# A change to a kernel

A Trainium2 kernel in raw Bass. Each change is traced through the code before it is run; then its result is given, and at the end why.

## The inputs

From the reference program:

~~~python
kernel_name = 'mk_flamingo_gated_d1_seqx_r4_3ae2ac'
~~~

The reference program's inputs, by name, type and shape:

~~~text
x: float32 [8, 512, 256]
ctx_1024: float32 [8, 512, 256]
g_xattn: float32 [1]
g_ffn: float32 [1]
L0_xattn_Wq: float32 [256, 256]
L0_xattn_bq: float32 [256]
L0_xattn_Wk: float32 [256, 256]
L0_xattn_bk: float32 [256]
L0_xattn_Wv: float32 [256, 256]
L0_xattn_bv: float32 [256]
L0_xattn_Wo: float32 [256, 256]
L0_xattn_bo: float32 [256]
L0_ffn_clip_x: float32 [1]
L0_ffn_clip_down: float32 [1]
L0_ffn_w_gate: float32 [704, 256]
L0_ffn_w_up: float32 [704, 256]
L0_ffn_w_down: float32 [256, 704]
~~~

## The kernel

This version passes the check below. Parts that the changes do not touch are left out, as marked.

~~~python
from contextlib import ExitStack
import concourse.bass as bass
from concourse import mybir
F32 = mybir.dt.float32
BF16 = mybir.dt.bfloat16
I16 = mybir.dt.int16
ALU = mybir.AluOpType
ACT = mybir.ActivationFunctionType
AX = mybir.AxisListType
RMAX = bass.bass_isa.ReduceOp.max
P = 128
B, S, D, H = 8, 512, 256, 16
DK = D // H
NC = S // P
DC = D // P
CT = B * P
BANK = 512
I = 704
IC = (I + P - 1) // P
IL = I - (IC - 1) * P
EPS = 1e-5
QMAX = 127.0
MAGIC = 12582912.0
LOWEST = -3.0e38
K_WRITTEN = (0, 1, 2)
Q_WRITTEN = (0, 3, 6)
# ... lines 27 to 31 left out
def row_copies(is_q, c):
    return [(is_q, c, *rows) for rows in (K_COPIED, Q_COPIED)[is_q]]
# ... lines 34 to 36 left out
def copy_rows(sp, k_stack, q_stack, what, k_copied, q_copied):
    is_q, c, dst, src = what
    stack, done = (q_stack, q_copied[c]) if is_q else (k_stack, k_copied[c])
    rows = stack[c].rearrange("h (r d) x -> h r (d x)", d=DK)
    sp.dma_start(rows[:, slice(*dst), :], rows[:, slice(*src), :]).then_inc(done, 16)
def bcast_rows(vec, n):
    return vec.rearrange("(a n) -> a n", a=1).to_broadcast([P, n])
# ... lines 44 to 48 left out
def spin(nc, count, out, weights, moving):
    for _ in range(count):
        nc.tensor.matmul(out, weights, moving, start=True, stop=True)
class Chain:
    def __init__(self, eng, sem):
        self.eng, self.sem, self.n = eng, sem, 0
    def __call__(self, ins):
        self.n += 1
        ins.then_inc(self.sem, 1)
        self.eng.wait_ge(self.sem, self.n)
KRING = 4
PARTS = 3
NT = NC * B
TB = 4
GB = 3
HALF = P // 2
# ... lines 65 to 68 left out
def load_pair(sp, p, k_stack, q_stack, even, odd, both, loaded):
    def rows(tile, stack, h, plan):
# ... lines 71 to 75 left out
    if even is not None:
        rows(even[0:HALF], k_stack, 2 * p, K_MAX_ROWS)
    if both is not None:
        for j in range(2):
            rows(both[j * HALF:(j + 1) * HALF], q_stack, 2 * p + j, Q_MAX_ROWS)
    if odd is not None:
        rows(odd[HALF:P], k_stack, 2 * p + 1, K_MAX_ROWS)
def prepare(nc, sem, x, ctx_in, wq, bq, wk, bk, wv, bv, wg, wu, wd, k_stack, q_stack, keep):
    wT, wd_T, w_scale, wd_row = keep["wT"], keep["wd_T"], keep["w_scale"], keep["wd_row"]
# ... lines 85 to 88 left out
    with ExitStack() as es:
        def sb(name, shape, dt=F32):
            return es.enter_context(nc.sbuf_tensor(name, shape, dt))
# ... lines 92 to 97 left out
        wq_s = sb("wq_s", [P, DC, D])
        wk_s = sb("wk_s", [P, DC, D])
        wv_s = sb("wv_s", [P, DC, D])
        bv_s = sb("bv_s", [P, D])
        rest = sb("rest", [P, UB, BANK])
        parts = sb("parts", [P, GB, 3, CT], BF16)
        wrow = sb("wrow", [P, 2 * IC, D])
        wrq = sb("wrq", [P, 2 * IC, D], BF16)
        wq_p = sb("wq_p", [P, DC, D])
        wk_p = sb("wk_p", [P, DC, D])
# ... lines 108 to 118 left out
        psT = es.enter_context(nc.psum_tensor("psT", [P, 2, BANK], F32))
        psP = es.enter_context(nc.psum_tensor("psP", [P, PSLOTS, BANK], F32))
        psV = es.enter_context(nc.psum_tensor("psV", [P, 2, BANK], F32))
        s = {n: sem(n) for n in (
# ... lines 123 to 126 left out
        x_loaded = [sem(f"x_loaded{i}") for i in range(2)]
        c_loaded = [sem(f"c_loaded{i}") for i in range(2)]
# ... lines 129 to 161 left out
        with nc.Block() as block:
            @block.sync
            def _(sp):
# ... lines 165 to 177 left out
                sp.dma_start(bv_s[:], bcast_rows(bv, D)).then_inc(s["v_w_loaded"], 16)
                load_ctx(1)
                load_x(1)
                for i, w in enumerate((wg, wu)):
                    sp.dma_start(wrow[:, i * IC:i * IC + IC - 1, :],
                                 w[0:(IC - 1) * P, :].rearrange("(c p) n -> p c n", p=P)).then_inc(s["ffn_w_loaded"], 16)
                    for half in range(2):
                        sp.dma_start(wrow[half * IL:(half + 1) * IL, i * IC + IC - 1, :], w[(IC - 1) * P:I, :]
                                     ).then_inc(s["ffn_w_loaded"], 16)
                sp.dma_start(drow, wd.rearrange("(c p) n -> p c n", p=P)).then_inc(s["ffn_w_loaded"], 16)
                for c in range(NC):
# ... lines 189 to 192 left out
                    for g in range(GROUPS):
# ... lines 194 to 203 left out
                        stack, written = ((k_stack, K_WRITTEN), (q_stack, Q_WRITTEN))[m]
                        h0 = dc * (H // DC)
                        for part, r in enumerate(written):
                            sp.dma_start(stack[c, h0:h0 + H // DC, r * DK:(r + 1) * DK, :].rearrange("h d x -> d h x"),
                                         parts[:, u % GB, part, :]).then_inc(stacked[u % GB], 16)
# ... lines 209 to 211 left out
            def _(pool):
# ... lines 213 to 217 left out
                for u in range(NC * UN):
                    g, n = u // 2, u % 2
                    col = slice(n * BANK, (n + 1) * BANK)
# ... lines 221 to 225 left out
                pool.memset(keep["k_first"][HALF:P], 0.0).then_inc(s["k_zeroed"], 1)
# ... lines 227 to 230 left out
            def _(pe):
# ... lines 232 to 252 left out
                def project(c, i):
# ... lines 254 to 263 left out
                    for kc in range(DC):
                        last = nc.tensor.matmul(psP[:, u % PSLOTS, :], w_p[:, kc, dc * P:(dc + 1) * P],
                                                aT[:, kc, n * BANK:(n + 1) * BANK],
                                                start=kc == 0, stop=kc == DC - 1)
                    last.then_inc(s["projected"], 1)
                def project_v(v):
# ... lines 270 to 274 left out
                    for j in range(2):
                        b = 2 * b2 + j
                        for kc in range(DC):
                            last = nc.tensor.matmul(psV[:, v % 2, j * D:(j + 1) * D],
# ... lines 279 to 281 left out
                def turn_weights(t):
# ... lines 283 to 289 left out
                    for dc in range(DC):
# ... lines 291 to 296 left out
                        else:
                            for half in range(2):
                                last = nc.tensor.transpose(turned[half * IL:(half + 1) * IL], drq[:, dc, i:i + IL],
# ... lines 300 to 326 left out
            def _(act):
# ... lines 328 to 330 left out
                def copy_ctx(k):
# ... lines 332 to 336 left out
                    nc.scalar.activation(cT[:, c % 2, w // 2, (w % 2) * BANK:(w % 2 + 1) * BANK],
                                         psT[:, k % 2, :], ACT.Copy).then_inc(s["c_copied"], 1)
                def store_weights(t):
                    act.wait_ge(s["w_turned"], t + 1)
                    if t < 2 * IC:
                        nc.scalar.activation(
                            wT[:, t // IC, :, (t % IC) * P:(t % IC + 1) * P],
                            psT[:, t % 2, :].bitcast(BF16)[:, 0:2 * P].rearrange("p (c n) -> p c n", n=P),
                            ACT.Copy).then_inc(s["w_stored"], 1)
                    else:
                        nc.scalar.activation(wd_T[:, t - 2 * IC, :], psT[:, t % 2, :].bitcast(BF16)[:, 0:D],
                                             ACT.Copy).then_inc(s["w_stored"], 1)
                def second_part(u):
                    g, n = u // 2, u % 2
                    act.wait_ge(s["rest_ready"], u + 1)
                    nc.scalar.activation(parts[:, g % GB, 1, n * BANK:(n + 1) * BANK], rest[:, u % UB, :],
                                         ACT.Copy).then_inc(s["part2_ready"], 1)
                act.wait_ge(s["ones_set"], 1)
                nc.scalar.activation(warm[:], ones[:, 0:B], ACT.Sqrt).then_inc(s["warmed"], 1)
                def permute(w_p, w_s, loaded):
                    act.wait_ge(s[loaded], 16)
                    nc.scalar.activation(w_p[:].rearrange("p c (e d h) -> p (c e) d h", e=DC, d=DK),
                                         w_s[:].rearrange("p c (e h d) -> p (c e) d h", e=DC, d=DK),
                                         ACT.Copy).then_inc(s["w_permuted"], 1)
# ... lines 361 to 365 left out
                for c in range(NC):
                    for i in range(UN):
# ... lines 368 to 374 left out
                        nc.scalar.activation(parts[:, g % GB, 0, n * BANK:(n + 1) * BANK], psP[:, u % PSLOTS, :],
# ... lines 376 to 392 left out
                nc.scalar.activation(wd_row[:], psT[:, 0, 0:D], ACT.Copy).then_inc(s["w_stored"], 1)
            @block.vector
            def _(dve):
                step = Chain(dve, s["chain"])
                def variance(c):
# ... lines 398 to 401 left out
                    step(last)
                    for b in range(B):
                        last = nc.vector.bn_aggr(mv[:, b, :], stats[:, b, :])
                    step(last)
                    nc.vector.tensor_scalar(ve[:], mv[:, :, 1], EPS, None, ALU.add).then_inc(s["var_ready"], 1)
                def normalise(c):
                    xc = xb[:, c % 2]
                    dve.wait_ge(s["root_ready"], c + 1)
                    step(nc.vector.reciprocal(rstd[:], root[:]))
                    step(nc.vector.tensor_tensor(tmp[:], rstd[:], rstd[:], ALU.mult))
                    step(nc.vector.tensor_tensor(tmp[:], tmp[:], ve[:], ALU.mult))
                    step(nc.vector.tensor_scalar(tmp[:], tmp[:], -0.5, 1.5, ALU.mult, ALU.add))
                    step(nc.vector.tensor_tensor(rstd[:], rstd[:], tmp[:], ALU.mult))
                    for b in range(B):
                        last = nc.vector.tensor_scalar(xc[:, b, :], xc[:, b, :], mv[:, b, 0:1], rstd[:, b:b + 1],
                                                       ALU.subtract, ALU.mult)
                    last.then_inc(s["xn_ready"], 1)
                def copy_x(k):
# ... lines 420 to 423 left out
                    nc.vector.tensor_copy(xT[:, c % 2, w // 2, (w % 2) * BANK:(w % 2 + 1) * BANK],
                                          psT[:, k % 2, :]).then_inc(s["x_copied"], 1)
                def store_v(v):
# ... lines 427 to 430 left out
                    for j in range(2):
                        last = nc.vector.tensor_tensor(
                            vpad[:, c, 2 * b2 + j, :].rearrange("p (r e d) -> p r e d", e=3, d=DK)[:, :, 0:3:2, :],
                            psV[:, v % 2, j * D:(j + 1) * D].rearrange("p (r e d) -> p r e d", e=2, d=DK),
                            bv_s[:].rearrange("p (r e d) -> p r e d", e=2, d=DK), ALU.add)
                    last.then_inc(s["v_stored"], 1)
                def weight_steps():
# ... lines 438 to 445 left out
                    for src, _, at, rows, n in regions:
                        last = nc.vector.tensor_reduce(w_max[0:rows, at:at + n], src, AX.X, ALU.max,
# ... lines 448 to 450 left out
                    wstep(nc.vector.tensor_scalar(w_scale[:], w_max[:], 1.0 / QMAX, None, ALU.mult))
                    wstep(nc.vector.reciprocal(w_inv[:], w_scale[:]))
                    for src, _, at, rows, n in regions:
                        for j in range(n):
                            last = nc.vector.tensor_scalar(src[:, j, :], src[:, j, :], w_inv[0:rows, at + j:at + j + 1],
                                                           MAGIC, ALU.mult, ALU.add)
# ... lines 457 to 460 left out
                    for src, dst, at, rows, n in regions:
# ... lines 462 to 465 left out
                    for dc in range(DC):
                        last = nc.vector.tensor_scalar(diag[:, dc, :], ident[:],
                                                       w_scale[:, 2 * IC + dc:2 * IC + dc + 1], None, ALU.mult)
# ... lines 469 to 473 left out
                for c in range(NC):
                    for i in range(UN):
# ... lines 476 to 481 left out
                        nc.vector.scalar_tensor_tensor(
                            out=rest[:, u % UB, :], in0=psP[:, u % PSLOTS, :], scalar=(bk_s, bq_s)[m][:, dc:dc + 1],
                            in1=parts[:, g % GB, 0, n * BANK:(n + 1) * BANK], op0=ALU.add, op1=ALU.subtract
# ... lines 485 to 494 left out
                        for _ in range(weight_pieces(c, i)):
                            next(pieces, None)
                for _ in pieces:
# ... lines 498 to 500 left out
def maxima(nc, sem, k_stack, q_stack, keep):
# ... lines 502 to 505 left out
    RING = 2
    COPIED = NC - 1
    COUPLES = H // 2
    with ExitStack() as es:
        def head_tile(name):
            return es.enter_context(nc.sbuf_tensor(name, [P, NC, CT], BF16))
# ... lines 512 to 518 left out
        even_loaded, odd_loaded = ([sem(f"{n}{i}") for i in range(2)] for n in ("even_loaded", "odd_loaded"))
        scored, copied, direct, updated, tiles_zeroed, folded = (
            sem(n) for n in ("max_scored", "max_copied", "max_direct", "max_updated", "tiles_zeroed", "max_folded"))
        with nc.Block() as block:
            @block.sync
            def _(sp):
# ... lines 525 to 544 left out
            def _(pe):
# ... lines 546 to 569 left out
            def _(pool):
                zeros = (k_odd[0], slice(0, HALF)), (k_even[1], slice(HALF, P)), (k_odd[1], slice(0, HALF))
                for n, (tile, rows) in enumerate(zeros):
                    if n:
                        pool.wait_ge(tiles_zeroed, n)
                    pool.memset(tile[rows], 0.0).then_inc(tiles_zeroed, 1)
            @block.scalar
            def _(act):
                for g in range(H * GROUPS):
                    if g > RING:
                        act.wait_ge(updated, g - RING)
                    for kc in range(COPIED):
                        act.wait_ge(scored, g * NC + (kc + 1))
                        dst = copies[:, g % RING, kc, :] if g else high[:, kc, :]
                        nc.scalar.activation(dst, ps[:, kc, :], ACT.Copy).then_inc(copied, 1)
                nc.scalar.activation(spare[:], keep["zero_w"][:, 0:1], ACT.Exp)
            @block.vector
            def _(dve):
# ... lines 588 to 603 left out
def store_sums(sp, rows_out, out_s, stored, some=range(B)):
    for b in some:
        rows = slice(32 * (b % (B // 2)), 32 * (b % (B // 2) + 1))
        sp.dma_start(rows_out[:, :, b, :].rearrange("a (r p) q -> p (a r) q", p=32),
                     out_s[rows, :].rearrange("p (r b q) -> p r b q", b=2, q=P)[:, :, b // (B // 2), :]).then_inc(stored, 16)
def attend(nc, sem, k_stack, q_stack, out_parts, ffn_small, x_first, x_rest, keep):
# ... lines 610 to 618 left out
    RING = 12
    BLOCKS = 2 * B
# ... lines 621 to 650 left out
    with ExitStack() as es:
        def sb(name, shape, dt=F32):
            return es.enter_context(nc.sbuf_tensor(name, shape, dt))
        e = sb("e", [P, RING, QP, BLOCKS, 2])
        partial = sb("partial", [P, QP, len(GROUPS) + 1, 2])
        summed = sb("summed", [P, P])
# ... lines 657 to 659 left out
        banks.append(es.enter_context(nc.psum_tensor("acc_last", [P, BANK], F32))[:])
        acc, ps, recip_v = banks[0:2] + banks[-2:], banks[2:2 + SCORES], banks[2 + SCORES]
        (scored, exped, sum_done, recip_ready, recip_copied, pool_scaled, dve_scaled, multiplied,
         gathered, shift_set, bo_loaded, bo_split) = (sem(n) for n in ("scored", "exped", "sum_done", "recip_ready",
# ... lines 664 to 667 left out
        def by_pairs(vec, n):
            return vec.rearrange("p (q a i) -> p q a i", a=1, i=2).to_broadcast([P, QP, n, 2])
        with nc.Block() as block:
            @block.sync
            def _(sp):
# ... lines 673 to 701 left out
                sp.dma_start(out_s[:, 0:D], bcast_rows(bo, D)).then_inc(bo_loaded, 16)
# ... lines 703 to 707 left out
                for j, g in enumerate(scalars):
# ... lines 709 to 718 left out
            def _(pe):
                def scores(qc, i, half):
                    kc, h = i // H, i % H
                    n = qc * (2 * STEPS) + 2 * i + half
                    bank = ps[n % SCORES]
                    if half == 0:
# ... lines 725 to 731 left out
                    else:
                        nc.tensor.matmul(bank[:], minus[:], shift_at(qc, kc).to_broadcast([P, HB, P]),
                                         start=True, stop=False, skip_group_check=True)
                    for j in range(HB):
                        b = half * HB + j
# ... lines 737 to 754 left out
                def clear(j):
                    nc.tensor.matmul(acc[j][:], zero_w[:],
                                     zero_w[:, 0:1].to_broadcast([P, BANK]), start=True, stop=False,
                                     skip_group_check=True)
                def chunk(qc, first):
                    for j in range(CHUNK):
                        for half in range(4):
                            scores(qc, 2 * j + half // 2, half % 2)
# ... lines 763 to 777 left out
                for n, p in enumerate(range(ALL_PAIRS - LAG, ALL_PAIRS)):
# ... lines 779 to 784 left out
            def _(act):
                def gather(qc, j):
                    act.wait_ge(multiplied, (qc + 1) * CHUNK - PAIRS + BANK_PAIRS * (j + 1))
                    part = slice(j * BANK, (j + 1) * BANK)
                    nc.scalar.activation(out_s[:, part], acc[j][:], ACT.Copy).then_inc(gathered, 1)
                def chunk(qc, first):
                    for j in range(CHUNK):
# ... lines 792 to 794 left out
                        for half in range(4):
                            n = 4 * p + half
                            act.wait_ge(scored, n + 1)
                            nc.scalar.activation(
                                e_at(p, half * HB, (half + 1) * HB).rearrange("p q z i -> p z q i"),
                                ps[n % SCORES][:].rearrange("p (z q i) -> p z q i", z=HB, i=2),
                                ACT.Exp, scale=DK ** -0.5).then_inc(exped, 1)
                            if preset(n + SCORES - 1):
                                act.wait_ge(exped, n)
                                nc.scalar.activation(ps[(n - 1) % SCORES][:].rearrange("p (b q) -> p b q", q=P),
                                                     shift_at((p + 1) // CHUNK, (p + 1) % CHUNK // PAIRS).to_broadcast([P, HB, P]),
                                                     ACT.Copy, scale=-1.0).then_inc(shift_set, 1)
# ... lines 807 to 820 left out
            def _(pool):
                def split_bias():
                    step = Chain(pool, bo_split)
                    left, parts = out_s[:, 0:D], keep["bo_parts"]
                    mid, low = slice(32, 64), slice(64, 96)
                    pool.wait_ge(bo_loaded, 16)
                    step(nc.gpsimd.tensor_copy(parts[:], left[0:96]))
                    nc.gpsimd.tensor_tensor(left[mid], left[mid], parts[mid], ALU.subtract)
                    step(nc.gpsimd.tensor_tensor(left[low], left[low], parts[low], ALU.subtract))
                    nc.gpsimd.tensor_copy(parts[mid], left[mid])
                    step(nc.gpsimd.tensor_copy(parts[low], left[low]))
                    step(nc.gpsimd.tensor_tensor(left[low], left[low], parts[low], ALU.subtract))
                    step(nc.gpsimd.tensor_copy(parts[low], left[low]))
                pool.memset(keep["ones_w"][:], 1.0 / 32).then_inc(keep["ones_set"], 1)
                split_bias()
                for p in range(ALL_PAIRS):
# ... lines 837 to 840 left out
                    part = e_at(p, 0, share)
                    nc.gpsimd.tensor_tensor(part, part, by_pairs(recip[:, r % 2, :], share), ALU.mult
                                            ).then_inc(pool_scaled, 1)
            @block.vector
            def _(dve):
                def scale(p):
# ... lines 847 to 850 left out
                    part = e_at(p, share, BLOCKS)
                    nc.vector.tensor_tensor(part, part, by_pairs(recip_v[:, (r % 2) * P:(r % 2 + 1) * P], BLOCKS - share),
                                            ALU.mult).then_inc(dve_scaled, 1)
# ... lines 854 to 858 left out
                def invert(r, n):
                    done = groups_before(r + 1) + r
                    dve.wait_ge(sum_done, done)
                    nc.vector.tensor_reduce(summed[:].rearrange("p (q i) -> p q i", i=2),
# ... lines 863 to 867 left out
                    nc.vector.reciprocal(recip[:, r % 2, :], summed[:]).then_inc(recip_ready, 1)
# ... lines 869 to 871 left out
                for r in range(NC * NC):
                    for k, (p, n) in enumerate(groups(r)):
                        if r:
                            if k == 0:
                                dve.wait_ge(sum_done, groups_before(r) + r)
                            if p % PAIRS < PAIRS - 1:
                                for i in range(n):
                                    scale(p + i - PAIRS)
                                if p % PAIRS + n == PAIRS - 1:
                                    scale(p + n - PAIRS)
                        add_up(p, n, k)
                    invert(r, len(list(groups(r))))
                for p in range(ALL_PAIRS - PAIRS, ALL_PAIRS):
                    scale(p)
def project_item(nc, n, bank, keep):
    ones_w, bo_parts, oT, wo_s = keep["ones_w"], keep["bo_parts"], keep["oT"], keep["wo_s"]
    c, b2 = n // (B // 2), n % (B // 2)
    nc.tensor.matmul(bank[:], ones_w[:], bo_parts[:].rearrange("p (a d) -> p a d", a=1).to_broadcast([PARTS * 32, 2, D]),
                     start=True, stop=False, skip_group_check=True)
    for j in range(2):
        b = 2 * b2 + j
        for m in range(DC):
            last = nc.tensor.matmul(bank[:, j * D:(j + 1) * D], oT[:, c, m, b * P:(b + 1) * P], wo_s[:, m, :],
                                    start=False, stop=m == DC - 1, skip_group_check=True)
    last.then_inc(keep["y_ready"], 1)
def ffn(nc, sem, x, out_parts, out, keep):
    wd_T, w_scale, wd_row = keep["wd_T"], keep["w_scale"], keep["wd_row"]
    gates, oT, hs = keep["gates"], keep["oT"], keep["hs"]
    o_v = out.rearrange("b (c p) d -> c p b d", p=P)
    NB = NT // TB
    PAIRS = B // 2
    PAIR_ITEMS = 2 * IC - 1
    ITEMS = NB // 2 * PAIR_ITEMS
    def first_item(n):
        return n // 2 * PAIR_ITEMS + (n % 2) * (IC - 1)
    def items_of(n):
        return range(first_item(n), first_item(n + 1))
    def tile_of(k):
        i = k % PAIR_ITEMS
        return i if i < IC - 1 else IC - 1 if i == IC - 1 else i - IC
    def readers_end(n):
        return n // 2 * PAIR_ITEMS + (PAIR_ITEMS if n % 2 else IC)
    with ExitStack() as es:
        def sb(name, shape, dt=F32):
            return es.enter_context(nc.sbuf_tensor(name, shape, dt))
# ... lines 917 to 919 left out
        tanh_g = sb("tanh_g", [P, 2])
        clip = sb("clip", [P, 2])
        x2 = sb("x2", [P, NT, D])
        xn = sb("xn", [P, NT, D])
        xmax = sb("xmax", [P, NB])
        amax = sb("amax", [P, 4])
        x_scale = sb("x_scale", [P, 3])
        h_scale = sb("h_scale", [P, 3])
        hmax = sb("hmax", [P, NB // 2 * PAIR_ITEMS // 2])
        gscale = sb("gscale", [P, 2 * IC])
        row = sb("row", [P, D])
        s = {n: sem("f_" + n) for n in (
            "exp_ready", "tanh_ready", "y_scaled", "x2_ready", "shift_ready",
            "xn_ready", "var_ready", "root_ready", "xmax_ready", "xmax_all", "rounded", "xn_turned",
            "xqT_ready", "gu_ready", "sil_ready", "u_ready", "h_dve", "h_pool", "hmax_ready", "hmax_turned", "top_ready", "ones_row_set", "id_f", "hmax_all", "h_rounded",
            "hq_ready", "down_ready", "down_used", "sum_ready", "chain1", "chain2")}
        x_loaded = keep["x_loaded"]
        written = sem("f_written")
        turning, psX = keep["turning"], keep["psX"]
        def turn(pe, n, m):
            if n >= NB:
# ... lines 941 to 943 left out
            for k in range(TB):
                last = nc.tensor.transpose(psX[:, m, k * P:(k + 1) * P], xn[:, n * TB + k, m * P:(m + 1) * P], ident_f[:])
            last.then_inc(s["xn_turned"], 1)
        with keep["projecting"] as e1:
            def sb1(name, shape, dt=F32):
                return e1.enter_context(nc.sbuf_tensor(name, shape, dt))
# ... lines 950 to 957 left out
            psS = e1.enter_context(nc.psum_tensor("psS", [P, 4, BANK // 4], F32))
            ve, tmp, newton = psS[:, 0, 0:NT], psS[:, 1, 0:NT], psS[:, 2, 0:NT]
            with nc.Block() as block:
                @block.sync
                def _(sp):
# ... lines 963 to 969 left out
                def _(pool):
                    add_identity(pool, ident_f[:], 1.0, s["id_f"])
                    for n in range(NT // 2):
                        c = n // PAIRS
                        t = slice(2 * n, 2 * n + 2)
# ... lines 975 to 977 left out
                        b = slice(2 * n - c * B, 2 * n - c * B + 2)
                        given = keep["x_rest"][:, c - 1, b, :] if c else keep["x_first"][:, b, :]
                        nc.gpsimd.tensor_tensor(x2[:, t, :], xn[:, t, :], given, ALU.add).then_inc(s["x2_ready"], 1)
# ... lines 981 to 983 left out
                def _(pe):
# ... lines 985 to 998 left out
                    spin(nc, 3, psY[:, 0, :], wT[:, 0, 0, 0:P], wT[:, 0, 0, 0:BANK])
                @block.scalar
                def _(act):
                    act.wait_ge(keep["small_loaded"], 16 * 5)
                    nc.scalar.activation(tanh_g[:], gates[:, 0:2], ACT.Tanh).then_inc(s["tanh_ready"], 1)
                    nc.scalar.activation(minus_exp[:], gates[:, 2:4], ACT.Exp, scale=-1.0).then_inc(s["exp_ready"], 1)
                    act.wait_ge(s["tanh_ready"], 1)
                    def scaled(n):
                        act.wait_ge(keep["y_ready"], n + 1)
                        nc.scalar.activation(xn[:, 2 * n:2 * n + 2, :],
                                             psY[:, n % SLOTS, :].rearrange("p (a d) -> p a d", a=2), ACT.Copy,
                                             scale=tanh_g[:, 0:1]).then_inc(s["y_scaled"], 1)
                    def root_of(c):
                        act.wait_ge(s["var_ready"], c + 1)
                        t = slice(c * B, (c + 1) * B)
                        nc.scalar.activation(root[:, t], ve[:, t], ACT.Sqrt).then_inc(s["root_ready"], 1)
                    def normal(n):
                        act.wait_ge(s["shift_ready"], n // 2 + 1)
                        for k in range(n * TB, (n + 1) * TB):
                            ins = nc.scalar.activation(xn[:, k, :], x2[:, k, :], ACT.Identity, scale=rstd[:, k:k + 1],
                                                       bias=nbias[:, k:k + 1])
                        ins.then_inc(s["xn_ready"], 1)
                    for c in range(NC):
                        for b2 in range(PAIRS):
                            scaled(c * PAIRS + b2)
# ... lines 1024 to 1030 left out
                    normal(NB - 2)
                    nc.scalar.activation(spare[:], tanh_g[:, 0:1], ACT.Silu)
                @block.vector
                def _(dve):
                    step = Chain(dve, s["chain1"])
                    def statistics(n):
# ... lines 1037 to 1039 left out
                        step(ins)
                    def variance(c):
                        for t in range(c * B, (c + 1) * B):
                            ins = nc.vector.bn_aggr(mv[:, t, :], stats[:, t, :])
                        step(ins)
                        t = slice(c * B, (c + 1) * B)
                        nc.vector.tensor_scalar(ve[:, t], mv[:, t, 1], EPS, None, ALU.add).then_inc(s["var_ready"], 1)
                    def scale_and_shift(c):
                        t = slice(c * B, (c + 1) * B)
                        dve.wait_ge(s["root_ready"], c + 1)
                        step(nc.vector.reciprocal(rstd[:, t], root[:, t]))
                        step(nc.vector.tensor_tensor(tmp[:, t], ve[:, t], rstd[:, t], ALU.mult))
                        step(nc.vector.scalar_tensor_tensor(out=tmp[:, t], in0=tmp[:, t], scalar=-0.5, in1=rstd[:, t],
                                                            op0=ALU.mult, op1=ALU.mult))
                        step(nc.vector.scalar_tensor_tensor(out=newton[:, t], in0=tmp[:, t], scalar=1.5, in1=rstd[:, t],
                                                            op0=ALU.add, op1=ALU.mult))
                        nc.vector.tensor_copy(rstd[:, t], newton[:, t])
                        nc.vector.scalar_tensor_tensor(out=nbias[:, t], in0=mv[:, t, 0], scalar=-1.0, in1=newton[:, t],
                                                       op0=ALU.mult, op1=ALU.mult).then_inc(s["shift_ready"], 1)
                    def maximum(n):
                        if n < NB - 1:
                            dve.wait_ge(s["xn_ready"], n + 1)
                        return nc.vector.tensor_reduce(xmax[:, n:n + 1], xn[:, n * TB:(n + 1) * TB, :], AX.XY, ALU.max,
                                                       apply_absolute_value=True)
                    for c in range(NC):
# ... lines 1065 to 1069 left out
                        if c == NC - 1:
                            dve.wait_ge(s["exp_ready"], 1)
                            step(nc.vector.tensor_scalar(clip[:], minus_exp[:], 1.0, None, ALU.add))
                            step(nc.vector.reciprocal(clip[:], clip[:]))
                            scale_and_shift(c)
                        if c:
                            step(maximum(2 * c - 2))
                            step(maximum(2 * c - 1))
                    for k in range((NB - 1) * TB, NT):
                        ins = nc.vector.tensor_scalar(xn[:, k, :], x2[:, k, :], mv[:, k, 0:1], rstd[:, k:k + 1],
                                                      ALU.subtract, ALU.mult)
                    step(ins)
                    step(maximum(NB - 1))
                    step(maximum(NB - 2))
                    nc.vector.tensor_reduce(amax[:, 0:1], xmax[:], AX.X, ALU.max).then_inc(s["xmax_ready"], 1)
                    dve.wait_ge(s["xmax_all"], 1)
                    step(nc.vector.tensor_tensor(x_scale[:, 0:1], clip[:, 0:1], amax[:, 1:2], ALU.mult))
                    step(nc.vector.tensor_scalar(x_scale[:, 1:2], x_scale[:, 0:1], 1.0 / QMAX, None, ALU.mult))
                    step(nc.vector.reciprocal(x_scale[:, 2:3], x_scale[:, 1:2]))
                    step(nc.vector.tensor_scalar(gscale[:], w_scale[:, 0:2 * IC], x_scale[:, 1:2], None, ALU.mult))
        GB, UB, SB = 2, 4, 6
        POOL_I = (1, 3, 5, 7, 9)
        with ExitStack() as e2:
            xi = e2.enter_context(nc.sbuf_tensor("xi", [P, 2, DC, BANK], I16))
            xqT = e2.enter_context(nc.sbuf_tensor("xqT", [P, 2, DC, BANK], BF16))
            sil = e2.enter_context(nc.sbuf_tensor("sil", [P, SB, BANK], F32))
            up = e2.enter_context(nc.sbuf_tensor("up", [P, 2, BANK], F32))
            ones_row = e2.enter_context(nc.sbuf_tensor("ones_row", [1, P], F32))
            top = e2.enter_context(nc.sbuf_tensor("top", [1, 1], F32))
            psG = e2.enter_context(nc.psum_tensor("psG", [P, GB, BANK], F32))
# ... lines 1100 to 1106 stand in the diff
            def wait_product(eng, k):
                dve_n, pool_n = counts(k + 1)
                eng.wait_ge(s["h_dve"], dve_n)
                if pool_n:
                    eng.wait_ge(s["h_pool"], pool_n)
            def wait_up(pe, k):
                if by_pool(k):
                    pe.wait_ge(s["u_ready"], counts(k + 1)[1])
                else:
                    pe.wait_ge(s["h_dve"], counts(k + 1)[0])
            with nc.Block() as block:
                @block.scalar
                def _(act):
                    def rounds(n, m):
                        if n >= NB:
                            return
                        if n >= 2 and m == 0:
                            act.wait_ge(s["xqT_ready"], n - 1)
                        act.wait_ge(s["xn_turned"], DC * n + m + 1)
                        nc.scalar.activation(xi[:, n % 2, m], psX[:, m], ACT.Copy, scale=x_scale[:, 2:3]
                                             ).then_inc(s["rounded"], 1)
                    rounds(0, 0)
                    rounds(0, 1)
                    for n in range(NB):
                        for i, k in enumerate(items_of(n)):
# ... lines 1132 to 1135 left out
                            nc.scalar.activation(sil[:, k % SB, :], psG[:, k % GB, :], ACT.Silu,
                                                 scale=gscale[:, j:j + 1]).then_inc(s["sil_ready"], 1)
                            if by_pool(k):
# ... lines 1139 to 1141 left out
                                nc.scalar.activation(up[:, m % 2, :], psU[:, k % UB, :], ACT.Copy,
                                                     scale=gscale[:, IC + j:IC + j + 1]).then_inc(s["u_ready"], 1)
# ... lines 1144 to 1158 left out
                def _(dve):
                    def integers(n):
# ... lines 1161 to 1163 left out
                        nc.vector.tensor_scalar(xqT[:, n % 2], xi[:, n % 2], -QMAX - 1.0, QMAX, ALU.max, ALU.min
                                                ).then_inc(s["xqT_ready"], 1)
                    def part_max(part):
                        wait_product(dve, 2 * part + 1)
                        return nc.vector.tensor_reduce(hmax[:, part:part + 1], hs[:, 2 * part:2 * part + 2], AX.XY, ALU.max,
                                                       apply_absolute_value=True)
                    step = Chain(dve, s["chain2"])
                    integers(0)
                    for n in range(NB):
                        for i, k in enumerate(items_of(n)):
                            j = tile_of(k)
                            if not by_pool(k):
                                dve.wait_ge(s["sil_ready"], k + 1)
                                nc.vector.scalar_tensor_tensor(
                                    out=hs[:, k, :], in0=psU[:, k % UB, :],
                                    scalar=gscale[:, IC + j:IC + j + 1], in1=sil[:, k % SB, :],
                                    op0=ALU.mult, op1=ALU.mult).then_inc(s["h_dve"], 1)
                            if i == (2 if n else 4) and n + 1 < NB:
                                integers(n + 1)
                            if k % 2 and k > 1:
                                part_max(k // 2 - 1)
                    step(part_max(ITEMS // 2 - 1))
                    nc.vector.tensor_reduce(amax[:, 2:3], hmax[:], AX.X, ALU.max).then_inc(s["hmax_ready"], 1)
                    dve.wait_ge(s["hmax_turned"], 1)
                    nc.vector.tensor_reduce(top[:], turned_max[0:1, 0:P], AX.X, ALU.max).then_inc(s["top_ready"], 1)
                    dve.wait_ge(s["hmax_all"], 1)
# ... lines 1190 to 1196 stand in the diff
                    for k in range(ITEMS):
                        if by_pool(k):
                            m = counts(k)[1]
                            pool.wait_ge(s["u_ready"], m + 1)
                            nc.gpsimd.tensor_tensor(hs[:, k, :], up[:, m % 2, :], sil[:, k % SB, :],
                                                    ALU.mult).then_inc(s["h_pool"], 1)
                @block.tensor
                def _(pe):
                    spin(nc, 4, psG[:, 1, :], wT[:, 0, 0, 0:P], wT[:, 0, 0, 0:BANK])
                    for n in range(NB):
                        pe.wait_ge(s["xqT_ready"], n + 1)
                        for i, k in enumerate(items_of(n)):
                            if n == 0 and i in (1, 2):
                                turn(pe, 1, i - 1)
                            elif n == 0 and i == 4:
                                turn(pe, 2, 0)
                            elif n == 1 and i == 0:
                                turn(pe, 2, 1)
                            elif n == 1 and i in (2, 4):
                                turn(pe, 3, i // 4)
                            elif n > 1 and i in (1, 3):
                                turn(pe, n + 2, i // 3)
                            j = tile_of(k)
                            if k >= GB:
                                pe.wait_ge(s["sil_ready"], k - GB + 1)
                            for w, dst, slot in ((0, psG, k % GB), (1, psU, k % UB)):
                                if w == 1 and k >= UB:
                                    wait_up(pe, k - UB)
                                for half in range(2 if j == IC - 1 else 1):
                                    rows = slice(half * IL, (half + 1) * IL) if j == IC - 1 else slice(0, P)
                                    for m in range(DC):
                                        last = nc.tensor.matmul(
                                            dst[rows, slot, :], wT[:, w, m, j * P + rows.start:j * P + rows.stop],
                                            xqT[:, half if j == IC - 1 else n % 2, m, :], start=m == 0, stop=m == DC - 1)
                            last.then_inc(s["gu_ready"], 1)
                    pe.wait_ge(s["rounded"], DC * NB)
                    spin(nc, 12, psX[:, 1, :], wT[:, 0, 0, 0:P], wT[:, 0, 0, 0:BANK])
                    pe.wait_ge(s["ones_row_set"], 1)
                    pe.wait_ge(s["hmax_ready"], 1)
                    nc.tensor.matmul(turned_max[0:1, 0:P], amax[:, 2:3], ident_f[:], start=True, stop=True
                                     ).then_inc(s["hmax_turned"], 1)
                    pe.wait_ge(s["top_ready"], 1)
                    nc.tensor.matmul(spread_max[:, 0:1], ones_row[:], top[:], start=True, stop=True
                                     ).then_inc(s["hmax_all"], 1)
        turning.close()
        with ExitStack() as e3:
            RING = 2 * PAIR_ITEMS
            hq = e3.enter_context(nc.sbuf_tensor("hq", [P, RING, BANK], BF16))
            hi = e3.enter_context(nc.sbuf_tensor("hi", [P, PAIR_ITEMS, BANK], I16))
            def halves(n):
                a, z = readers_end(n - 1) if n else 0, readers_end(n)
# ... lines 1248 to 1260 stand in the diff
                @block.vector
                def _(dve):
                    def clipped(a, z, conversions):
                        dve.wait_ge(s["h_rounded"], conversions)
# ... lines 1265 to 1307 stand in the diff
                                                 wd_T[:, j, :], start=j == 0, stop=False)
                            rows = slice(n % 2 * IL, (n % 2 + 1) * IL)
# ... lines 1310 to 1325 stand in the diff
    keep_wT = nc.dram_tensor("keep_wT", [P, 2, DC, IC * P], BF16, kind="Internal").ap()
    out_parts = nc.dram_tensor("out_parts", [NC, D, B, P], F32, kind="Internal").ap()
    with ExitStack() as ctx:
        def sem(name):
            return ctx.enter_context(nc.semaphore(name))
        def sb(name, shape, dt):
            return ctx.enter_context(nc.sbuf_tensor(name, shape, dt))
        V_LEN = (H // 2) * 3 * DK
        sizes = (("qs", H * CT // 2), ("vpad", NC * B * V_LEN), ("ks", KRING * CT // 2), ("out_s", 4 * BANK))
        arena = sb("arena", [P, NT // TB * IC * BANK], F32)
        at, piece = 0, {}
        for name, size in sizes:
            piece[name] = arena[:, at:at + size]
            at += size
        assert at <= NT // TB * IC * BANK
        tokens = piece["qs"].rearrange("p (m i b d) -> p m i b d", m=2, i=2, d=D)
        keep = {
            "wd_T": sb("wd_T", [P, IC, D], BF16),
            "w_scale": sb("w_scale", [P, 2 * IC + DC], F32),
            "wd_row": sb("wd_row", [P, D], F32),
            "wo_s": sb("wo_s", [P, DC, D], F32),
            "bo_parts": sb("bo_parts", [PARTS * 32, D], BF16),
            "gates": sb("gates", [P, 4], F32),
            "ones_w": sb("ones_w", [PARTS * 32, P], BF16),
            "ones_set": sem("ones_w_set"),
            "y_ready": sem("y_ready"),
# ... lines 1352 to 1355 left out
            "xb": tokens[:, 0], "cb": tokens[:, 1],
# ... lines 1357 to 1359 left out
            "k_first": piece["qs"][:, 0:B * D].bitcast(BF16).rearrange("p (c x) -> p c x", c=NC),
            "q_first": piece["qs"][:, 2 * B * D:3 * B * D].bitcast(BF16).rearrange("p (c x) -> p c x", c=NC),
            "hs": arena[:].rearrange("p (k x) -> p k x", x=BANK),
            "k_loaded": [sem(f"k_loaded{i}") for i in range(KRING)],
            "q_loaded": [sem(f"q_loaded{h}") for h in range(H)],
            "o_loaded": [sem(f"o_loaded{c}") for c in range(NC)],
            "small_loaded": sem("small_loaded"),
            "wT_dram": keep_wT,
            "x_rest": piece["vpad"][:, 0:(NC - 1) * B * D].rearrange("p (c b d) -> p c b d", c=NC - 1, d=D),
            "x_first": piece["ks"].rearrange("p (b d) -> p b d", d=D),
            "x_loaded": [sem(f"x_again{c}") for c in range(NC)],
            "stored": sem("stored"),
        }
        with ExitStack() as att:
# ... lines 1374 to 1376 left out
            keep["stacked"] = [sem(f"stacked{i}") for i in range(GB)]
            keep["first_loaded"] = sem("first_loaded")
            keep["k_copied"] = [sem(f"k_copied{c}") for c in range(NC)]
            keep["q_copied"] = [sem(f"q_copied{c}") for c in range(NC)]
            keep["wT_saved"], keep["wT_loaded"] = sem("wT_saved"), sem("wT_loaded")
            turned_weights = ExitStack()
            keep["wT"] = turned_weights.enter_context(nc.sbuf_tensor("wT", [P, 2, DC, IC * P], BF16))
            prepare(nc, sem, x, ctx_in, wq, bq, wk, bk, wv, bv, wg, wu, wd, k_stack, q_stack, keep)
            maxima(nc, sem, k_stack, q_stack, keep)
            turned_weights.close()
            keep["turning"], keep["projecting"] = ExitStack(), ExitStack()
            keep["psX"] = keep["turning"].enter_context(nc.psum_tensor("psX", [P, DC, BANK], F32))
            keep["psY"] = keep["projecting"].enter_context(nc.psum_tensor("psY", [P, SCORES + 2, BANK], F32))
            attend(nc, sem, k_stack, q_stack, out_parts, (wo, bo, g_x, g_f, clip_x, clip_d),
                   x[:, 0:P, :].rearrange("b p d -> p b d"), x[:, P:S, :].rearrange("b (c p) d -> c p b d", p=P), keep)
        ffn(nc, sem, x, out_parts, out, keep)
# ... lines 1393 to 1395 left out
def kernel(**inputs):
# ... lines 1397 to 1406 left out
    out = nc.dram_tensor("out_dram", (B, S, D), F32, kind="ExternalOutput").ap()
# ... lines 1408 to 1410 left out
~~~

## The check

Each version is built for the chip and then run in the instruction-level simulator with its race detector on. The run must end, and the outputs must be finite and agree with the reference within bounds. A version can fail by a data race, a semaphore race, a deadlock, NaN or inf, wrong values, a read of memory that it has not written, or a refusal by the build. The simulator fills memory that was never written with NaN and refuses most reads of bytes that still belong to an earlier tile.

## Change 1, to the kernel above

~~~diff
--- before.py
+++ after.py
@@ -1100,7 +1100,7 @@
             psU = e2.enter_context(nc.psum_tensor("psU", [P, UB, BANK], F32))
             turned_max, spread_max = (psX[:, i, :] for i in range(2))
             def by_pool(k):
-                return k % PAIR_ITEMS in POOL_I
+                return k % PAIR_ITEMS in POOL_I and k != ITEMS - 2
             def counts(k):
                 pool_n = sum(by_pool(i) for i in range(k))
                 return k - pool_n, pool_n
@@ -1190,7 +1190,6 @@
                     step(nc.vector.tensor_tensor(h_scale[:, 0:1], clip[:, 1:2], spread_max[:, 0:1], ALU.mult))
                     step(nc.vector.tensor_scalar(h_scale[:, 1:2], h_scale[:, 0:1], 1.0 / QMAX, None, ALU.mult))
                     step(nc.vector.reciprocal(h_scale[:, 2:3], h_scale[:, 1:2]))
-                    step(nc.vector.tensor_scalar(row[:], wd_row[:], h_scale[:, 1:2], tanh_g[:, 1:2], ALU.mult, ALU.mult))
                 @block.gpsimd
                 def _(pool):
                     pool.memset(ones_row[:], 1.0).then_inc(s["ones_row_set"], 1)
@@ -1248,13 +1247,20 @@
                 return ((a, a + IC // 2), (a + IC // 2, z))
             def in_ring(a, z, size):
                 return slice(a % size, a % size + z - a)
+            def tokens(t):
+                return slice(t * P, (t + 1) * P)
+            ENDS = ((0, 2), (2, 3), (3, 4))
+            row_ready = sem("f_row_ready")
             psD = e3.enter_context(nc.psum_tensor("psD", [P, 4, 2 * BANK], F32))
             with nc.Block() as block:
                 @block.scalar
                 def _(act):
-                    for n in range(NB):
+                    for t in range(TB):
+                        nc.scalar.activation(hi[:, 0:IC, tokens(t)], hs[:, 0:IC, tokens(t)], ACT.Copy,
+                                             scale=h_scale[:, 2:3]).then_inc(s["h_rounded"], 1)
+                    for n in range(1, NB):
                         if n >= 2:
-                            act.wait_ge(s["hq_ready"], n - 1)
+                            act.wait_ge(s["hq_ready"], TB + n - 2)
                         for a, z in halves(n):
                             nc.scalar.activation(hi[:, in_ring(a, z, PAIR_ITEMS)], hs[:, a:z], ACT.Copy,
                                                  scale=h_scale[:, 2:3]).then_inc(s["h_rounded"], 1)
@@ -1265,43 +1271,49 @@
                         return nc.vector.tensor_scalar(hq[:, in_ring(a, z, RING)], hi[:, in_ring(a, z, PAIR_ITEMS)], -QMAX - 1.0, QMAX,
                                                        ALU.max, ALU.min)
                     HALF = TB // 2
-                    def scaled(n, half):
-                        if half == 0:
-                            dve.wait_ge(s["down_ready"], n + 1)
-                        t = slice(n * TB + HALF * half, n * TB + HALF * (half + 1))
+                    def scaled(n, part, t0, t1):
+                        if part == 0 or n == NB - 1:
+                            dve.wait_ge(s["down_ready"], n + part + 1 if n == NB - 1 else n + 1)
+                        t = slice(n * TB + t0, n * TB + t1)
                         nc.vector.tensor_tensor(
-                            xn[:, t, :], psD[:, n % 4, half * BANK:(half + 1) * BANK].rearrange("p (t d) -> p t d", d=D),
-                            row[:].rearrange("p (a d) -> p a d", a=1).to_broadcast([P, HALF, D]), ALU.mult
+                            xn[:, t, :], psD[:, n % 4, t0 * D:t1 * D].rearrange("p (t d) -> p t d", d=D),
+                            row[:].rearrange("p (a d) -> p a d", a=1).to_broadcast([P, t1 - t0, D]), ALU.mult
                         ).then_inc(s["down_used"], 1)
-                    def summed(n, half):
-                        dve.wait_ge(s["down_used"], 2 * n + half + 1)
-                        t = slice(n * TB + HALF * half, n * TB + HALF * (half + 1))
+                    def summed(n, part, t0, t1):
+                        dve.wait_ge(s["down_used"], 2 * n + part + 1)
+                        t = slice(n * TB + t0, n * TB + t1)
                         nc.vector.tensor_tensor(xn[:, t, :], xn[:, t, :], x2[:, t, :], ALU.add).then_inc(s["sum_ready"], 1)
-                    for n in range(NB):
-                        (a, middle), (_, z) = halves(n)
-                        if n == 0:
-                            clipped(a, middle, 1)
-                            a = middle
+                    for t in range(TB):
+                        dve.wait_ge(s["h_rounded"], t + 1)
+                        nc.vector.tensor_scalar(hq[:, 0:IC, tokens(t)], hi[:, 0:IC, tokens(t)], -QMAX - 1.0, QMAX,
+                                                ALU.max, ALU.min).then_inc(s["hq_ready"], 1)
+                    nc.vector.tensor_scalar(row[:], wd_row[:], h_scale[:, 1:2], tanh_g[:, 1:2], ALU.mult, ALU.mult
+                                            ).then_inc(row_ready, 1)
+                    for n in range(1, NB):
+                        (a, _), (_, z) = halves(n)
                         if n >= 4:
                             dve.wait_ge(s["down_ready"], n - 3)
-                        clipped(a, z, 2 * n + 2).then_inc(s["hq_ready"], 1)
-                        if n:
-                            scaled(n - 1, 0)
-                            scaled(n - 1, 1)
-                            summed(n - 1, 0)
-                            summed(n - 1, 1)
-                    scaled(NB - 1, 0)
-                    summed(NB - 1, 0)
-                    scaled(NB - 1, 1)
-                    summed(NB - 1, 1)
+                        clipped(a, z, TB + 2 * n).then_inc(s["hq_ready"], 1)
+                        if n == 1:
+                            dve.wait_ge(row_ready, 1)
+                        for half in range(2):
+                            scaled(n - 1, half, half * HALF, (half + 1) * HALF)
+                        for half in range(2):
+                            summed(n - 1, half, half * HALF, (half + 1) * HALF)
+                    for part, (t0, t1) in enumerate(ENDS):
+                        scaled(NB - 1, part, t0, t1)
+                        summed(NB - 1, part, t0, t1)
                 @block.tensor
                 def _(pe):
                     spin(nc, 6, psD[:, 3, 0:BANK], wd_T[:, 0, 0:P], wd_T[:, 0:2, :])
                     for n in range(NB):
-                        pe.wait_ge(s["hq_ready"], n + 1)
+                        if n:
+                            pe.wait_ge(s["hq_ready"], TB + n)
                         if n >= 4:
                             pe.wait_ge(s["down_used"], 2 * (n - 3))
                         for t in range(TB):
+                            if n == 0:
+                                pe.wait_ge(s["hq_ready"], t + 1)
                             for j in range(IC - 1):
                                 k = (halves(n)[0][0] + j) % RING
                                 nc.tensor.matmul(psD[:, n % 4, t * D:(t + 1) * D], hq[:, k, t * P:(t + 1) * P],
@@ -1310,16 +1322,17 @@
                             k = (n // 2 * PAIR_ITEMS + IC - 1) % RING
                             last = nc.tensor.matmul(psD[:, n % 4, t * D:(t + 1) * D], hq[rows, k, t * P:(t + 1) * P],
                                                     wd_T[rows, IC - 1, :], start=False, stop=True)
-                        last.then_inc(s["down_ready"], 1)
+                            if t + 1 == TB or n == NB - 1 and t:
+                                last.then_inc(s["down_ready"], 1)
                 @block.sync
                 def _(sp):
                     for n in range(NB):
-                        for half in range(2):
-                            sp.wait_ge(s["sum_ready"], 2 * n + half + 1)
-                            c, b0 = n * TB // B, n * TB % B + 2 * half
-                            t = n * TB + 2 * half
-                            sp.dma_start(o_v[c, :, b0:b0 + 2, :], xn[:, t:t + 2, :]).then_inc(written, 16)
-                    sp.wait_ge(written, 16 * 2 * NB)
+                        for part, (t0, t1) in enumerate(ENDS if n == NB - 1 else ((0, 2), (2, 4))):
+                            sp.wait_ge(s["sum_ready"], 2 * n + part + 1)
+                            c, b0 = n * TB // B, n * TB % B
+                            sp.dma_start(o_v[c, :, b0 + t0:b0 + t1, :], xn[:, n * TB + t0:n * TB + t1, :]
+                                         ).then_inc(written, 16)
+                    sp.wait_ge(written, 16 * (2 * NB + 1))
 def flamingo_block(nc, x, ctx_in, g_x, g_f, wq, bq, wk, bk, wv, bv, wo, bo, clip_x, clip_d, wg, wu, wd, out):
     k_stack = nc.dram_tensor("k_stack", [NC, H, P, CT], BF16, kind="Internal").ap()
     q_stack = nc.dram_tensor("q_stack", [NC, H, P, CT], BF16, kind="Internal").ap()
~~~

### Trace

1. The diff, hunk by hunk.
- Hunk 1: `by_pool` drops item `ITEMS - 2`; touches `counts`, `h_dve`, `h_pool`, `u_ready`, `up`, `psU`.
- Hunk 2: the write of `row` leaves the second block.
- Hunk 3: new `tokens`, `ENDS`, `row_ready`; ScalarE rounds group 0 in four token pieces; `h_rounded` and `hq_ready` counts move.
- Hunk 4: VectorE clips group 0 in four pieces, writes `row`, and handles the last group in three parts; touches `hq`, `hi`, `psD`, `xn`, `down_ready`, `down_used`, `sum_ready`; TensorE's `hq_ready` waits move.
- Hunk 5: `down_ready` is also raised after t = 1, 2 of the last group; the stores follow `ENDS`; `written` ends at 16 × 17.

2. Constants. NC = 4, NT = 32, TB = 4, NB = 8, IC = 6, IL = 64, PAIR_ITEMS = 11, ITEMS = 44, RING = 22, D = 256. `readers_end`: n=0 gives 6, n=1 gives 11, n=2 gives 17, n=3 gives 22, n=7 gives 44. Group 0 is items 0..5, so `0:IC` covers the same slots as the old `halves(0)`. `psD` is [128, 4, 1024] fp32. A slot is two banks of 512 columns: t = 0, 1 fall in the first bank and t = 2, 3 in the second.

3. Hunk 1. Item 42 has 42 % 11 = 9, so it belonged to the pool and now goes to VectorE. Do the counts stay consistent? All printed users call `by_pool` or `counts`. The pool total becomes 19 and the VectorE total 25. VectorE at k = 42 runs `dve.wait_ge(s["sil_ready"], 43)`, reads `psU[:, 2]` and `sil[:, 0]`, and writes `hs[:, 42]`. ScalarE's Silu for 42 follows `gu_ready`, which is raised on the last `psU` matmul; that ScalarE wait is among the lines left out. `part_max(21)` calls `wait_product(dve, 43)`, which gives `counts(44)` = (25, 19). Both values are reached. The wait for reuse of `sil` slots is also left out.

4. `row`. The new write reads `wd_row`, `h_scale` and `tanh_g`, all written in earlier blocks under those names. The two pointer scalars are both fp32, as required for a shared dtype. The first reader is `scaled(0, ...)` at n = 1, behind `dve.wait_ge(row_ready, 1)`. The `step` removed from the second block guarded only `row`; `reciprocal(h_scale[:, 2:3], ...)` keeps its own `step`. The read after write on one engine is closed by `row_ready`.

5. `h_rounded`. The four pieces give 1..4. Group n ≥ 1 adds two, ending at 4 + 2n: 6 for n = 1 and 18 for n = 7. VectorE waits `t + 1` for the pieces and `TB + 2 * n` in `clipped`, which match. The operand `hi[:, 0:6, tokens(t)]` is a [128, 6, 128] pattern with steps inside the partition row, legal for both engines.

6. `hq_ready`. The pieces give 1..4 and group n gives 4 + n. TensorE waits `t + 1` for n = 0 and `TB + n` afterwards: 5 for n = 1, 11 for n = 7. In group 0 the matmuls of tile t read `hq[:, k, t*P:(t+1)*P]` for k = 0..4 and slot 5, which piece t wrote. Reuse of `hi`: group 2 writes slots 0..5 (11 % 11 = 0) after `hq_ready >= TB + 0` = 4, when all four pieces have been read. Group 3 writes slots 6..10 after 5, which is group 1's clip. Group 7 waits 9, group 5's clip. Group 1 writes slots 6..10, disjoint from group 0, and needs no wait. Reuse of `hq`: group 4 writes slots 0..5 after `down_ready >= 1`. Slot 5 is also read by group 1, whose `down_ready` is 2. Is that covered? `scaled(1, 0)` runs in trip n = 2 and waits `down_ready >= 2` earlier on the VectorE queue, so slot 5 is free.

7. `down_ready`. The condition parses as `t + 1 == TB or (n == NB - 1 and t)`. Groups 0..6 give 1..7. Group 7 gives 8 after t = 1, 9 after t = 2 and 10 after t = 3. `scaled(7, part)` waits `n + part + 1` = 8, 9, 10. `scaled(6, 0)` waits 7. All values are reached. `down_used` gives 2n + 1 and 2n + 2 per group, then 15, 16, 17; `summed` waits `2 * n + part + 1` = 15, 16, 17. TensorE's `2 * (n - 3)` for n = 4 is 2, both reads of slot 0; for n = 7 it is 8, both reads of slot 3 by group 3.

8. Banks in group 7, slot 3 (banks 6 and 7 of `psD`). Part 0 reads columns 0:512, bank 6, after t = 1 has completed. TensorE is then writing t = 2 and t = 3 in columns 512:1024, bank 7, so part 0 is on a different bank. Part 1 reads `psD[:, 3, 512:768]`, bank 7, after `down_ready >= 9`, the last matmul of t = 2. What is TensorE doing then? The t loop has no wait for n = 7 between t = 2 and t = 3: `pe.wait_ge(s["hq_ready"], t + 1)` applies only when `n == 0`, and the `down_used` wait stands before the loop. So six matmuls write `psD[:, 3, 768:1024]`, bank 7, all 128 partitions. Does anything order part 1's read with those writes? The read waits for 9, not 10. Its other predecessor, `summed(7, 0)`, waits on `down_used` 15, a VectorE count. TensorE never waits on `down_used` 16. No semaphore orders the pair in either direction. The Trainium skill, "PSUM — Partial Sum Buffer", states that two engines on one bank and quadrant collide even at disjoint columns, and that guarding must be by bank, not by address. This is an unordered TensorE write and VectorE read of one bank. In time, VectorE's part 0 work may outlast the t = 3 matmuls, so an actual overlap depends on the schedule; the missing ordering does not. Part 2 waits 10 and is clear.

9. Accumulation bits. The `start=j == 0` matmul of t = 3 clears the bits of bank 7 but not the data, and t = 2's group has finished, since matmuls complete in program order. The values part 1 reads are therefore right if no collision corrupts them.

10. Stores. `sum_ready` reaches 15, 16, 17 for group 7, where c = 3 and b0 = 4. The slices are b 4:6, 6:7, 7:8 against `xn` 28:30, 30:31, 31:32, equal in shape. There are 14 + 3 = 17 stores, and the final wait is 16 × 17 = 272, the full total. One semaphore is added and no memory.

11. Weighing. Counts, ring reuse, `row` and the stores close in steps 3 to 7 and 10. The one open fault is step 8: `scaled(7, 1, 2, 3)` reads bank 7 of `psD` with no order against the t = 3 matmuls into the same bank. The bytes are disjoint, so the version would get through only if the check judged this pair by address, or by actual overlap in time and found none. The expected first failure is a PSUM bank conflict near the end of the run.

Verdict before the run: it fails with a data race (chance of passing: 30 in 100).

### Result

The version failed with a data race.

~~~text
PsumBankConflict: PSUM bank conflict (core 0): DVE READ(psD) and the earlier PE WRITE(psD) both use PSUM bank 7, partitions 0-31, and nothing orders them: the earlier instruction is PE instruction #5888 and engine DVE is only synchronized with PE instructions through #5883.
Prior Instruction I-13072 :  PE Matmult out=[dt.float32@psD_set+3840:[[4096, 128], [1, 256]]] in=[dt.bfloat16@wd_T_set+1024:[[1536, 128], [1, 256]], dt.bfloat16@hq_set+11136:[[11264, 128], [1, 128]]] start_tensor_calc=False stop_tensor_calc=False tile_size=(128, 128) tile_position=(0, 0) 
Current Instruction I-12852 : DVE TensorTensor wait:S[f_down_ready]>=9 out=[dt.float32@xn_set+7680:[[8192, 128], [1, 256]]] in=[dt.float32@psD_set+3584:[[4096, 128], [1, 256]], dt.float32@row_set:[[256, 128], [1, 256]]] op=AluOpType.mult  update:S[f_down_used]++1
~~~

## Trying a fix

Step 8 of the trace found this fault. The DVE TensorTensor that waits `f_down_ready` >= 9 is `scaled(7, 1, 2, 3)`, reading `psD` from 3584. The Matmult writing from 3840, PE #5888, is in t = 3. Both are in bank 7, and DVE is synchronized only through #5883. A repair needs separate banks for the two.

~~~diff
--- before.py
+++ after.py
@@ -1253,4 +1253,6 @@
             row_ready = sem("f_row_ready")
             psD = e3.enter_context(nc.psum_tensor("psD", [P, 4, 2 * BANK], F32))
+            def home(n, t):
+                return (n + 1) % 4 if n == NB - 1 and t == TB - 1 else n % 4
             with nc.Block() as block:
                 @block.scalar
@@ -1277,5 +1279,5 @@
                         t = slice(n * TB + t0, n * TB + t1)
                         nc.vector.tensor_tensor(
-                            xn[:, t, :], psD[:, n % 4, t0 * D:t1 * D].rearrange("p (t d) -> p t d", d=D),
+                            xn[:, t, :], psD[:, home(n, t0), t0 * D:t1 * D].rearrange("p (t d) -> p t d", d=D),
                             row[:].rearrange("p (a d) -> p a d", a=1).to_broadcast([P, t1 - t0, D]), ALU.mult
                         ).then_inc(s["down_used"], 1)
@@ -1315,11 +1317,13 @@
                             if n == 0:
                                 pe.wait_ge(s["hq_ready"], t + 1)
+                            elif n == NB - 1 and t == TB - 1:
+                                pe.wait_ge(s["down_used"], 2 * (n - 2))
                             for j in range(IC - 1):
                                 k = (halves(n)[0][0] + j) % RING
-                                nc.tensor.matmul(psD[:, n % 4, t * D:(t + 1) * D], hq[:, k, t * P:(t + 1) * P],
+                                nc.tensor.matmul(psD[:, home(n, t), t * D:(t + 1) * D], hq[:, k, t * P:(t + 1) * P],
                                                  wd_T[:, j, :], start=j == 0, stop=False)
                             rows = slice(n % 2 * IL, (n % 2 + 1) * IL)
                             k = (n // 2 * PAIR_ITEMS + IC - 1) % RING
-                            last = nc.tensor.matmul(psD[:, n % 4, t * D:(t + 1) * D], hq[rows, k, t * P:(t + 1) * P],
+                            last = nc.tensor.matmul(psD[:, home(n, t), t * D:(t + 1) * D], hq[rows, k, t * P:(t + 1) * P],
                                                     wd_T[rows, IC - 1, :], start=False, stop=True)
                             if t + 1 == TB or n == NB - 1 and t:
~~~

The t = 3 product of group 7 moves to slot 0, bank 1, so `scaled(7, 1, 2, 3)` has bank 7 to itself once `down_ready` is 9. Slot 0 was last read by group 4, whose second `scaled` raises `down_used` to 10. TensorE waits for that count, reached in VectorE's trip n = 5, so no cycle arises. No total or memory size changes. The remaining risk is a second fault that this one hid. Chance of passing: 88 in 100.

The patched version passed the check.

The pass bears out that the fault goes once the t = 3 product is in bank 1, apart from part 1's read in bank 7; the wait for `down_used` 10 does not order that pair, but keeps the moved writes behind group 4's reads of slot 0. The patched version was not run on a chip, and no hunk of the change was tested alone. The patch cures the fault, keeps all three parts of `ENDS`, and adds for the t = 3 matmuls only the wait for group 4's reads. The cause's "A repair needs separate banks for the two" is too strong: ordering the pair, with part 1 waiting for `down_ready` 10, would also do.

## Why change 1 failed

The rule is in the Trainium skill, "PSUM — Partial Sum Buffer": two engines that access one bank and quadrant at the same time collide even at disjoint columns. On a chip an overlap would raise `PSUM_COLLISION` and could corrupt the read (not run). Before the change `down_ready` came once per group, after t = 3, which kept every read of a slot behind all of that group's writes to it.

The trace in hindsight. Step 8 decided it, and steps 2 and 7 gave it the bank layout and the counts. Step 3 rested on left-out ScalarE waits for `gu_ready` and `sil` reuse; the patched version keeps `k != ITEMS - 2` and passed with it, though that hunk was not tested alone. Step 11's doubt is settled: the check judges by bank and by missing order, not by address or by overlap in time.

To carry over. When a change raises a matmul group's ready semaphore earlier so that a reader can start on part of a PSUM tile, map each part to its 512-column fp32 bank and check that TensorE's remaining writes go to another bank or to other 32-partition quadrants, or are ordered with the read; disjoint columns do not suffice.
